# A change to a kernel

A Trainium2 kernel in raw Bass. Each change is traced through the code before it is run; then its result is given, and at the end why.

## The inputs

The reference program's inputs, by name, type and shape:

~~~text
L0_attn_x: float32 [16, 256, 128]
L0_attn_W_re0: float32 [128, 64]
L0_attn_b_re0: float32 [64]
L0_attn_W_im0: float32 [128, 64]
L0_attn_b_im0: float32 [64]
L0_attn_W_re1: float32 [128, 64]
L0_attn_b_re1: float32 [64]
L0_attn_W_im1: float32 [128, 64]
L0_attn_b_im1: float32 [64]
L0_attn_W_gate: float32 [128, 128]
L0_attn_b_gate: float32 [128]
L0_ffn_Wg: float32 [128, 8]
L0_ffn_bg: float32 [8]
L0_ffn_W1: float32 [8, 128, 512]
L0_ffn_W2: float32 [8, 512, 128]
L0_ffn_W3: float32 [8, 128, 512]
~~~

## The kernel

This version passes the check below. Parts that the changes do not touch are left out, as marked.

~~~python
from contextlib import ExitStack
import numpy as np
import concourse.bass as bass
import concourse.mybir as mybir
F32 = mybir.dt.float32
F32R = mybir.dt.float32r
BF16 = mybir.dt.bfloat16
I32 = mybir.dt.int32
U32 = mybir.dt.uint32
ALU = mybir.AluOpType
ACT = mybir.ActivationFunctionType
X = mybir.AxisListType.X
P = 128
B, S, D = 16, 256, 128
TOK = B * S
NT = TOK // P
E, K, HID = 8, 2, 512
NC = HID // P
SC = 2
DP = D // SC
UW = 2 * SC * DP
GT = 8
NG = NT // GT
GB = GT // 2
HT4 = GT // 2
ROWS = K * GT
ROW = D + 1
REG = TOK + 2 * P
IDLE = E * REG
CT = 4
CHUNKS = NT // CT
EC = 3 * NC
EW = EC * P
DUMP = K * TOK
EPS = 1e-5
LOWEST = -3.0e38
R_VALS = np.linspace(0.999, 0.9, SC)
TH_VALS = np.linspace(0.01, 1.0, SC)
MOST = K * TOK // P + E - 1
SURE = [-(-(K * GT * P * (g + 1) - E * (P - 1)) // P) for g in range(NG - 1)]
FULL = [min(n, 34) for n in SURE]
PAIRS, REST = (MOST - FULL[-1] - (E - 1)) // 2, E
PHASE = [b - a for a, b in zip([0] + FULL, FULL)] + [PAIRS, REST]
WIDTH = [1] * (NG - 1) + [2, 1]
OPENS = [sum(PHASE[:g]) for g in range(NG + 1)]
UNITS = [w for n, w in zip(PHASE, WIDTH) for _ in range(n)]
J = len(UNITS)
TILE = [sum(UNITS[:j]) for j in range(J)]
TILES = sum(UNITS)
TURN, YB = 12, 8
FIRST_PAIR, WEIGHTS = OPENS[NG - 1], 3
def phase_of(j):
    return max(g for g in range(NG + 1) if OPENS[g] <= j)
def mixing_tables():
    blocks = np.zeros((P, SC, 2, 2, P), np.float64)
    sums = np.zeros((2, SC, S), np.float64)
    lag = np.arange(P)[None, :] - np.arange(P)[:, None]
    for i in range(SC):
        a = complex(np.complex64(float(R_VALS[i]) * np.exp(1j * float(TH_VALS[i]))))
        powers = float(np.float32(1.0 - float(R_VALS[i]))) * np.exp(np.log(a) * np.arange(S))
        for part, f in enumerate((powers.real, -powers.imag)):
            blocks[:, i, part, 0] = np.where(lag >= 0, f[np.maximum(lag, 0)], 0.0)
            blocks[:, i, part, 1] = f[lag + P]
            sums[part, i] = np.cumsum(f)
    return blocks.reshape(P, -1).astype(np.float32), sums.reshape(2, -1).astype(np.float32)
STEPS = {
    0: (("turn", 0),), 1: (("gate", 0),), 2: (("back", 0),), 3: (("project", 1, 0),), 4: (("project", 1, 2),),
    5: (("tokens", 2, 0),), 6: (("mix", 1, 0), ("tokens", 2, 1)), 7: (("logits", 2), ("mix", 1, 1)),
    9: (("turn", 1),), 10: (("places", 2), ("gate", 1)), 11: (("back", 1),), 12: (("count", 2),),
    13: (("project", 2, 0),), 14: (("project", 2, 2),), 15: (("mix", 2, 0),), 16: (("tokens", 3, 0),),
    17: (("mix", 2, 1), ("tokens", 3, 1)), 18: (("logits", 3),), 20: (("turn", 2),), 21: (("places", 3), ("gate", 2)),
    22: (("back", 2),), 23: (("count", 3),), 24: (("project", 3, 0),), 25: (("project", 3, 2),),
    27: (("mix", 3, 0),), 28: (("mix", 3, 1),), 30: (("turn", 3),), 31: (("gate", 3),), 32: (("back", 3),),
}
STATS_AT = {2: 0, 3: 10}
NORM_AT = {2: 4, 3: 14}
ROUTE_AT = {2: 8, 3: 19}
ROWS_AT = {2: 11, 3: 22}
SCATTER_AT = {2: 12, 3: 23}
PLAN_AT = {1: 3, 2: 14, 3: 25, 4: 31}
REST_AT = {0: 0, 1: 7, 2: 18, 3: 29}
ROWS_EACH, SCATTER_EACH, EACH = 2, 2, 2
HALF = ROWS // 2
ROUTE_STEPS, PLAN_STEPS, REST_STEPS = 20, 16, 6
CHOSEN, PAUSE = 17, 14
Y_EARLY = 3
WARM = 52
SPLIT, LAID = (0, 1, 2, 4, 3, 6), (5, 7)
PLACE = (0, 1, 2, 3, 0, 1, 2, 0)
X_LOAD_AT, XN_STORE_AT = {3: 8}, {2: 8, 3: 18}
TAIL_AT = {52: 0, 53: 1, 54: 2, 55: 3}
def steps_after(t):
    return STEPS.get(t, ())
def sent_down(j):
    if UNITS[j] == 1:
        return [j - 1] if j and UNITS[j - 1] == 2 else [j - 2] if j > 1 and UNITS[j - 2] == 1 else []
    return [j - 2, j - 1] if UNITS[j - 1] == 1 else [j - 1]
def build(nc, x, w_re0, b_re0, w_im0, b_im0, w_re1, b_re1, w_im1, b_im1, w_gate, b_gate,
          w_g, b_g, w1, w2, w3, mix, mix_sums, out):
    rows_dram = nc.dram_tensor("rows_dram", (IDLE + 2 * P, ROW), F32).ap()
    y_dram = nc.dram_tensor("y_dram", (K * TOK, D), F32).ap()
    xn_dram = nc.dram_tensor("xn_dram", (TOK, D), F32).ap()
    x_tiles = x.rearrange("b (h p) d -> p (b h) d", p=P)
    out_tiles = out.rearrange("b (h p) d -> p (b h) d", p=P)
    xn_tiles = xn_dram.rearrange("(p n) d -> p n d", p=P)
    y_tiles = y_dram.rearrange("(s p n) d -> p s n d", p=P, s=K)
    w_proj, b_proj = (w_re0, w_im0, w_re1, w_im1), (b_re0, b_im0, b_re1, b_im1)
    ctx = ExitStack()
    with ctx:
        def sb(name, shape, dt):
            return ctx.enter_context(nc.sbuf_tensor(name, shape, dt))
        def sem(name):
            return ctx.enter_context(nc.semaphore(name))
        ew = sb("ew", [P, E * EC, 2, P], F32R)
        pair = ew[:].rearrange("p c s d -> p (c s d)")[:, 0:K * NT * D].bitcast(F32).rearrange(
            "p (s n d) -> p s n d", s=K, d=D)
        stage = sb("stage", [P, 2 * EW], F32)
        silu = stage[:, 0:2 * HID].rearrange("p (k w) -> p k w", k=2)
        hid = stage[:, 2 * HID:4 * HID].rearrange("p (k w) -> p k w", k=2)
        y = stage[:, 4 * HID:6 * HID].rearrange("p (k d) -> p k d", d=D)
        pair_sum = stage[:, 0:4 * HID].rearrange("p (k w) -> p k w", w=HID)
        silu2 = stage[:, 4 * HID:6 * HID].rearrange("p (k w) -> p k w", w=HID)
        WB = 4
        gated = sb("gated", [P, NT, D], F32)
# ... lines 125 to 132 left out
        tanh_t = gated[:].rearrange("p (n i) d -> p n (i d)", i=HT4)
        ident = sb("ident", [P, P], F32)
        minus_r = sb("minus_r", [P, P], F32R)
        ones_bf = sb("ones_bf", [P, P], BF16)
        before = sb("before", [P, P], BF16)
# ... lines 138 to 142 left out
        PW = UW + E
# ... lines 144 to 150 left out
        tables = gated[:].rearrange("p i d -> p (i d)")
        ew_raw = [stage[:, 0:EW], stage[:, EW:2 * EW], tables[:, NT * D - EW:],
                  early[:, 2 * GT:4 * GT].rearrange("p i d -> p (i d)")[:, 0:EW]]
        ones, tables = tables[:, 0:P], tables[:, P:]
# ... lines 155 to 165 left out
        NW = 2 * NC * 2 * P
# ... lines 167 to 173 left out
        gap, turn_w = sb("gap", [P, GT], F32), sb("turn_w", [P, GT], F32)
        weight = sb("weight", [P, K, GT], F32)
        mask, prefix = sb("mask", [P, E, GT + 1], BF16), sb("prefix", [P, E, GT + 1], BF16)
        position = sb("position", [P, E, GT], F32)
        picked = sb("picked", [P, K, GT, E], F32)
        NMAX = max(PHASE)
        plan = sb("plan", [1, 2 * J + E], I32)
        steps = sb("steps", [1, NMAX], F32)
        count, avail, tile_end, jump, used, taken, hop = (
            sb(n, [1, E], F32) for n in ("count", "avail", "tile_end", "jump", "used", "taken", "hop"))
        base = sb("base", [1, 1], F32)
        padded, tiles_i, left_i, units_i = (sb(n, [1, E], I32) for n in ("padded", "tiles_i", "left_i", "units_i"))
        passed = sb("passed", [1, NMAX, E], F32)
        plan_f, plan_g = sb("plan_f", [1, 2, NMAX], F32), sb("plan_g", [1, NMAX], F32)
        row = sb("row", [P, TURN, ROW], F32)
        rt_hi, rt_lo = sb("row_t_hi", [P, 2 * P], F32R), sb("row_t_lo", [P, 2 * P], F32R)
        hid_t = sb("hid_t", [P, 4, HID], F32R)
        hid_t_lo = xt_hi_lo[:].rearrange("p s h d -> p (s h) d")
        banks = [ctx.enter_context(nc.psum_tensor(f"bank{i}", [P, 512], F32)) for i in range(8)]
        y_bank, rt_bank = banks[3], banks[4][:, 0:2 * P]
        xt_bank = [(banks[6], banks[0]), (banks[6], banks[7]), (banks[7], banks[7]), (banks[7], banks[7])]
        route_bank = [banks[4]] + [banks[7]] * (NG - 1)
        logits_at = [b[:, 0:2 * GT * E] for b in route_bank]
        pos_at = [b[:, 2 * GT * E:3 * GT * E] for b in route_bank]
        count_at = [b[:, 3 * GT * E:3 * GT * E + E] for b in route_bank]
        h_bank = ht_bank = gate_bank = banks[5:7]
        u_bank = [banks[0:4]] + [(banks[5], banks[6], banks[5], banks[6])] * (NG - 1)
        PAIRS = (2, 3, 0, 1)
        consts_in, proj_in, mix_in = sem("consts_in"), sem("proj_in"), sem("mix_in")
        filled, made = sem("filled"), sem("made")
        split_hi, split_lo = sem("split_hi"), sem("split_lo")
        mix_hi_done, mix_lo_done = sem("mix_hi_done"), sem("mix_lo_done")
        hb_ready, hb_done = sem("hb_ready"), sem("hb_done")
        x_first, x_in = sem("x_first"), [sem(f"x_in{k}") for k in range(2)]
        w_in = [sem(f"w_in{k}") for k in range(WB)]
        w_hi_done, w_lo_done = sem("w_hi_done"), sem("w_lo_done")
        w_hi_laid, lay_ready, w_laid = sem("w_hi_laid"), sem("lay_ready"), sem("w_laid")
        xn_out = [sem(f"xn_out{k}") for k in range(2)]
        stats_done, moments_done, var_done = sem("stats_done"), sem("moments_done"), sem("var_done")
        rstd_done, nmr_done = sem("rstd_done"), sem("nmr_done")
        xn_done = [sem(f"xn_done{k}") for k in range(2)]
        xt_ready, xt_hi_done, xt_lo_done = sem("xt_ready"), sem("xt_hi_done"), sem("xt_lo_done")
        logits_ready, route = sem("logits_ready"), sem("route")
        gap_done, turn_w_done, weight_done = sem("gap_done"), sem("turn_w_done"), sem("weight_done")
        prefix_done, pos_ready, idx_done = sem("prefix_done"), sem("pos_ready"), sem("idx_done")
        carry_done, count_ready, count_seen = sem("carry_done"), sem("count_ready"), sem("count_seen")
        ids_done, row_done = sem("ids_done"), sem("row_done")
        sent = [[sem(f"sent{q}_{half}") for half in range(2)] for q in range(NG)]
        planning, planned, pad_out = sem("planning"), sem("planned"), sem("pad_out")
        u_ready, u_hi_done, u_lo_done = sem("u_ready"), sem("u_hi_done"), sem("u_lo_done")
        h_ready, h_done = sem("h_ready"), sem("h_done")
        ht_ready, ht_hi_done, ht_lo_done = sem("ht_ready"), sem("ht_hi_done"), sem("ht_lo_done")
        gate_ready, tanh_done = sem("gate_ready"), sem("tanh_done")
        tanh_ready, gated_done = sem("tanh_ready"), sem("gated_done")
        standing_in = [sem(f"standing_in{k}") for k in range(WEIGHTS)]
        row_in = [sem(f"row_in{k}") for k in range(TURN)]
        y_out = [sem(f"y_out{k}") for k in range(TURN)]
        rt_ready, rt_hi_done, rt_lo_done = sem("rt_ready"), sem("rt_hi_done"), sem("rt_lo_done")
        a_ready, silu_done = sem("a_ready"), sem("silu_done")
        c_ready, hid_done = sem("c_ready"), sem("hid_done")
        hidt_ready, hidt_hi_done, hidt_lo_done = sem("hidt_ready"), sem("hidt_hi_done"), sem("hidt_lo_done")
        y_ready, y_done = sem("y_ready"), sem("y_done")
        tail_in, stored = sem("tail_in"), sem("stored")
        pair_in = [sem(f"pair_in{c}") for c in range(CHUNKS)]
        pair_sum_done, sum_ready, silu2_done = sem("pair_sum_done"), sem("sum_ready"), sem("silu2_done")
        prod_done, res_done = sem("prod_done"), sem("res_done")
        N_CONSTS = 8
        PARTS = len(TAIL_AT)
        PART = NT // PARTS
        block = ctx.enter_context(nc.Block())
        def chunk_of(t, c):
            return t[:, c * CT:(c + 1) * CT, :].rearrange("p i d -> p (i d)")
        flat = ew[:].rearrange("p c s d -> p (c s d)")
        def turning(j):
            n = UNITS[:j].count(2) % 2
            return banks[2 * n], banks[2 - 2 * n]
        def bank_of(j, half):
            return turning(j)[0] if half else banks[1]
        def hidden(j, half):
            t = TILE[j] + half
            if UNITS[j] == 2:
                return hid_t[:, t % 4], hid_t_lo[:, t % 4]
            return hid_t[:, t % 2], hid_t[:, 2 + t % 2]
        def row_turn(j):
            return sum(TILE[i] % TURN == TILE[j] % TURN for i in range(j))
        def loaded(eng, first, n, most):
            return nc.values_load_multi_w_load_instructions(
                plan[0:1, first:first + n], engines=[eng], min_val=0, max_val=most,
                skip_runtime_bounds_check_because="the plan is clamped to this range on the chip")[1]
        def all_results_out(eng):
            for k in range(TURN):
                eng.wait_ge(y_out[k], 16 * ((TILES - 1 - k) // TURN + 1))
        def load_pair(eng, c):
            eng.dma_start(pair[:, :, c * CT:(c + 1) * CT, :], y_tiles[:, :, c * CT:(c + 1) * CT, :]
                          ).then_inc(pair_in[c], 16)
        @block.sync
        def _(sp):
            def normed(q):
                for half in range(2):
                    sp.wait_ge(xn_done[half], HT4 * (q + 1))
            def tokens(q):
                if q > 1:
                    normed(q - 1 if q > 2 else 0)
                    sp.wait_ge(w_lo_done, SPLIT.index(3) + 1)
                first = 0 if q else HT4
                sp.dma_start(x_of[q][:, first:], x_tiles[:, q * GT + first:(q + 1) * GT, :]
                             ).then_inc(x_in[q % 2], 16)
            def weights(e):
                k = PLACE[e]
                if k == 3:
                    normed(0)
                if e >= WB:
                    sp.wait_ge(w_lo_done, SPLIT.index(max(d for d in range(e) if PLACE[d] == k)) + 1)
                for m, w in enumerate((w1, w3)):
                    sp.dma_start(ew_raw[k][:, m * HID:(m + 1) * HID], w[e]).then_inc(w_in[k], 16)
                sp.dma_start(ew_raw[k][:, 2 * HID:EW].rearrange("p (c d) -> p c d", c=NC),
                             w2[e].rearrange("(c p) d -> p c d", p=P)).then_inc(w_in[k], 16)
            def store_normed(q):
                normed(q)
                sp.dma_start(xn_tiles[:, q * GT:(q + 1) * GT, :], xn[q % 2]).then_inc(xn_out[q % 2], 16)
# ... lines 294 to 312 left out
            def tiles_at(start, n):
                return rows_dram[bass.ds(start, n * P), :].rearrange("(t p) w -> p t w", p=P)
# ... lines 315 to 374 left out
        def _(pool):
            pool.memset(ones, 1.0).then_inc(filled, 1)
            pool.memset(half_power[:], -0.5).then_inc(filled, 1)
            pool.wait_ge(filled, 2)
            pool.affine_select(out=ident[:], in_=ones, compare_op=ALU.is_equal, fill=0.0, base=0,
                               pattern=[[-1, P]], channel_multiplier=1).then_inc(made, 1)
            def inverse_deviation(q):
                pool.wait_ge(var_done, q + 1)
                if q:
                    for half in range(2):
                        pool.wait_ge(xn_done[half], HT4 * q)
                pool.tensor_tensor(rstd[:], var_eps[:], half_power[:], ALU.pow).then_inc(rstd_done, 1)
            def row_ids(q, half):
                n = half * HALF
                if q:
                    pool.wait_ge(sent[q - 1][half], 16 * HALF)
                pool.iota(rows[:, n:n + HALF, D].bitcast(U32), [[1, GT // 2], [TOK, K]], base=q * GT + n // K,
                          channel_multiplier=NT).then_inc(ids_done, 1)
# ... lines 393 to 458 left out
        def _(act):
# ... lines 460 to 466 left out
            act.activation(proj_hi[:], proj_raw[:, 0:UW], ACT.Copy).then_inc(split_hi, 1)
            def weights_hi(e):
                act.wait_ge(w_in[PLACE[e]], 48 * (PLACE[:e].count(PLACE[e]) + 1))
                act.activation(ew[:, e * EC:(e + 1) * EC, 0], ew_raw[PLACE[e]].rearrange("p (c d) -> p c d", c=EC),
                               ACT.Copy).then_inc(w_hi_done, 1)
            def weights_laid(e):
                for m in range(3):
                    act.wait_ge(lay_ready, 3 * LAID.index(e) + m + 1)
                    at = e * EC + m * NC
                    act.activation(ew[:, at:at + NC, 1], banks[m][:].rearrange("p (c d) -> p c d", c=NC),
                                   ACT.Copy).then_inc(w_laid, 1)
            def normed(q, half):
                act.wait_ge(nmr_done, q + 1)
                if q > 1 and half == 0:
                    act.wait_ge(xn_out[q % 2], q // 2 * 16)
                for i in range(half * HT4, (half + 1) * HT4):
                    act.activation(xn[q % 2][:, i], x_of[q][:, i], ACT.Identity, bias=nmr[:, i:i + 1],
                                   scale=rstd[:, i:i + 1]).then_inc(xn_done[half], 1)
            def tokens_hi(q, half):
                act.wait_ge(xt_ready, q * 2 + half + 1)
                act.activation(xt_hi[:, half], xt_bank[q][half][:], ACT.Copy).then_inc(xt_hi_done, 1)
            def projection_hi(q, first):
                for n in range(first, first + 2):
                    act.wait_ge(u_ready, q * NC + n + 1)
                    p = PAIRS[n]
                    act.activation(u_hi[:, 2 * p:2 * p + 2], u_bank[q][n][:].rearrange("p (i d) -> p i d", i=2),
                                   ACT.Copy).then_inc(u_hi_done, 1)
            def h_hi(q):
                for half in range(2):
                    act.wait_ge(ht_ready, q * 2 + half + 1)
                    act.activation(ht_hi[:, half], ht_bank[half][:], ACT.Copy).then_inc(ht_hi_done, 1)
            def gate_tanh(q):
                for half in range(2):
                    act.wait_ge(gate_ready, q * 2 + half + 1)
                    if q == 0:
                        act.wait_ge(split_lo, 4)
                        act.wait_ge(mix_lo_done, 1)
                    act.activation(tanh_t[:, 2 * q + half], gate_bank[half][:], ACT.Tanh, scale=0.5, bias=gbias[:]
                                   ).then_inc(tanh_done, 1)
            def turning_weight(q):
                act.wait_ge(gap_done, q + 1)
                act.activation(turn_w[:], gap[:], ACT.Tanh, scale=0.5).then_inc(turn_w_done, 1)
            def weighted_rows(q, first, end):
                if first == 0:
                    act.wait_ge(weight_done, q * 2 + 2)
                for n in range(first, end):
                    if q and n % HALF == 0:
                        act.wait_ge(sent[q - 1][n // HALF], 16 * HALF)
                    i, slot = n // K, n % K
                    act.activation(rows[:, n, 0:D], xn[q % 2][:, i], ACT.Copy,
                                   scale=weight[:, slot, i:i + 1]).then_inc(row_done, 1)
            def other_tables_hi():
                act.wait_ge(consts_in, 16 * N_CONSTS)
                act.activation(gate_hi[:], gate_raw, ACT.Copy).then_inc(split_hi, 1)
                act.wait_ge(made, 1)
                act.activation(minus_r[:], ident[:], ACT.Copy, scale=-1.0).then_inc(split_hi, 1)
                act.wait_ge(mix_in, 16)
                act.activation(mix_hi, mix_raw, ACT.Copy).then_inc(mix_hi_done, 1)
                act.wait_ge(hb_ready, 1)
                act.activation(h_bias[:].rearrange("p t d -> p (t d)"), h_bank[0][:, 0:2 * D], ACT.Copy
                               ).then_inc(hb_done, 1)
            normed(0, 1)
            tokens_hi(0, 0)
            tokens_hi(0, 1)
            weights_hi(0)
            other_tables_hi()
            weights_hi(1)
            normed(1, 0)
            turning_weight(0)
            weighted_rows(0, 0, 4)
            normed(1, 1)
            weighted_rows(0, 4, 8)
            projection_hi(0, 0)
            tokens_hi(1, 0)
            tokens_hi(1, 1)
            weights_hi(2)
            weighted_rows(0, 8, ROWS)
            weights_hi(4)
            projection_hi(0, 2)
            weights_hi(3)
            turning_weight(1)
            weights_hi(6)
            weighted_rows(1, 0, HALF)
            weights_laid(5)
            weights_laid(7)
            def after_step(name, q, *part):
                if name == "tokens":
                    tokens_hi(q, *part)
                elif name == "project":
                    projection_hi(q, *part)
                elif name == "turn":
                    h_hi(q)
                elif name == "gate":
                    gate_tanh(q)
            def row_hi(j):
                n = UNITS[j] * P
                act.wait_ge(rt_ready, j + 1)
                act.activation(rt_hi[:, 0:n], rt_bank[:, 0:n], ACT.Copy).then_inc(rt_hi_done, 1)
            def silu_of(t, bank):
                act.wait_ge(a_ready, t + 1)
                if t >= 2:
                    act.wait_ge(hid_done, t - 1)
                act.activation(silu[:, t % 2], bank[:], ACT.Silu).then_inc(silu_done, 1)
            def hidden_hi(j):
                for half in range(UNITS[j]):
                    t = TILE[j] + half
                    if UNITS[j] == 2:
                        if j == FIRST_PAIR and half == 0:
                            act.wait_ge(y_ready, j)
                        act.wait_ge(hid_done, t + 1)
                    else:
                        act.wait_ge(hidt_ready, UNITS[:j + 1].count(1))
                    act.activation(hidden(j, half)[0], (bank_of(j, half) if UNITS[j] == 2 else turning(j)[1])[:],
                                   ACT.Copy).then_inc(hidt_hi_done, 1)
            def spread(t):
                if t == 0:
                    weighted_rows(1, HALF, ROWS)
                for q, at in ROUTE_AT.items():
                    if t == at + 1:
                        turning_weight(q)
                for q, at in NORM_AT.items():
                    if at <= t < at + 2:
                        normed(q, t - at)
                for q, at in ROWS_AT.items():
                    if at <= t < at + ROWS // ROWS_EACH:
                        weighted_rows(q, (t - at) * ROWS_EACH, (t - at + 1) * ROWS_EACH)
# ... lines 593 to 610 left out
                        row_hi(j + 1)
                    if alone:
                        hidden_hi(j - 1)
                    spread(t)
            hidden_hi(J - 1)
            all_results_out(act)
            for c in range(1, CHUNKS, 2):
                load_pair(act, c)
            for c in range(CHUNKS):
                act.wait_ge(sum_ready, c + 1)
                if c >= 2:
                    act.wait_ge(prod_done, c - 1)
                act.activation(silu2[:, c % 2], banks[c][:], ACT.Silu).then_inc(silu2_done, 1)
        @block.vector
        def _(dve):
            def statistics(q, first, end):
                for i in range(first, end):
                    if i == (0 if q else HT4):
                        dve.wait_ge(x_in[q % 2], q // 2 * 16 + 16)
                    dve.bn_stats(stats[:, i], x_of[q][:, i]).then_inc(stats_done, 1)
            def means(q):
                dve.wait_ge(stats_done, q * GT + GT)
                for i in range(GT):
                    dve.bn_aggr(moments[:, q % 2, i], stats[:, i]).then_inc(moments_done, 1)
            def variance(q):
                dve.wait_ge(moments_done, q * GT + GT)
                dve.tensor_scalar(var_eps[:], moments[:, q % 2, :, 1], EPS, None, ALU.add).then_inc(var_done, 1)
            def shift_of_mean(q):
                dve.wait_ge(rstd_done, q + 1)
                if q:
                    dve.wait_ge(xn_done[1], HT4 * q)
                    if q > 1:
                        dve.wait_ge(xn_done[0], HT4 * q)
                dve.scalar_tensor_tensor(out=nmr[:], in0=moments[:, q % 2, :, 0], scalar=-1.0, in1=rstd[:],
                                         op0=ALU.mult, op1=ALU.mult).then_inc(nmr_done, 1)
            def weights_lo(e):
                dve.wait_ge(w_hi_done, SPLIT.index(e) + 1)
                dve.tensor_tensor(ew[:, e * EC:(e + 1) * EC, 1], ew_raw[PLACE[e]].rearrange("p (c d) -> p c d", c=EC),
                                  ew[:, e * EC:(e + 1) * EC, 0].bitcast(F32), ALU.subtract
                                  ).then_inc(w_lo_done, 1)
            def weights_hi(e):
                dve.wait_ge(w_in[PLACE[e]], 48 * (PLACE[:e].count(PLACE[e]) + 1))
                dve.tensor_copy(ew[:, e * EC:(e + 1) * EC, 0], ew_raw[PLACE[e]].rearrange("p (c d) -> p c d", c=EC)
                                ).then_inc(w_hi_laid, 1)
            def tokens_lo(q, half):
                dve.wait_ge(xt_hi_done, q * 2 + half + 1)
                dve.tensor_tensor(xt_lo[:, half], xt_bank[q][half][:], xt_hi[:, half].bitcast(F32),
                                  ALU.subtract).then_inc(xt_lo_done, 1)
            def projection_lo(q, first):
                for n in range(first, first + 2):
                    dve.wait_ge(u_hi_done, q * NC + n + 1)
                    p = PAIRS[n]
                    dve.tensor_tensor(u_lo[:, 2 * p:2 * p + 2], u_bank[q][n][:].rearrange("p (i d) -> p i d", i=2),
                                      u_hi[:, 2 * p:2 * p + 2].bitcast(F32), ALU.subtract).then_inc(u_lo_done, 1)
            def h_out(q, tb):
                if q == 0 and tb == 0:
                    dve.wait_ge(hb_done, 1)
                dve.wait_ge(h_ready, q * 2 + tb + 1)
                if q and tb == 0:
                    dve.wait_ge(gated_done, q * 2)
                    dve.wait_ge(ht_ready, q * 2)
                if q == 0:
                    dve.wait_ge(w_lo_done, SPLIT.index(3) + 1)
                dve.tensor_tensor(h.rearrange("p (b t) d -> p t b d", t=2)[:, tb],
                                  h_bank[tb][:].rearrange("p (b d) -> p b d", b=GB),
                                  h_bias[:, tb].unsqueeze(1).broadcast_to([P, GB, D]), ALU.add).then_inc(h_done, 1)
            def h_lo(q):
                for half in range(2):
                    dve.wait_ge(ht_hi_done, q * 2 + half + 1)
                    dve.tensor_tensor(ht_lo[:, half], ht_bank[half][:], ht_hi[:, half].bitcast(F32),
                                      ALU.subtract).then_inc(ht_lo_done, 1)
            def gated_out(q):
                for half in range(2):
                    dve.wait_ge(tanh_ready, q * 2 + half + 1)
                    dve.scalar_tensor_tensor(
                        out=gated[:, q * GT + half * HT4:q * GT + (half + 1) * HT4, :].rearrange("p i d -> p (i d)"),
                        in0=gate_bank[half][:], scalar=1.0,
                        in1=h[:, half * HT4:(half + 1) * HT4].rearrange("p i d -> p (i d)"),
                        op0=ALU.add, op1=ALU.mult).then_inc(gated_done, 1)
            chained, done = [0], [0]
            def chain(ins):
                ins.then_inc(route, 1)
                chained[0] += 1
# ... lines 694 to 760 left out
            def then(ins):
                ins.then_inc(planning, 1)
                done[0] += 1
            def planning_step(g, n):
                units, at, width = PHASE[g], OPENS[g], float(WIDTH[g] * P)
                if g == NG and n < 3:
                    return
                if n > 0:
                    dve.wait_ge(planning, done[0])
                ps = passed[:, 0:units]
                if n == 0:
                    dve.wait_ge(count_ready, g + 1)
                    then(dve.tensor_copy(count[:], count_at[g][0:1, :]))
                elif n == 1:
                    dve.sem_inc(count_seen, 1)
                    then(dve.tensor_scalar(padded[:], count[:], float(P - 1 if g == NG - 1 else 0), None, ALU.add))
                elif n == 2:
                    then(dve.tensor_scalar(tiles_i[:], padded[:], 7, None, ALU.arith_shift_right))
                elif n == 3:
                    then(dve.tensor_tensor(left_i[:], tiles_i[:], used[:], ALU.subtract))
                elif n == 4:
                    then(dve.tensor_scalar(units_i[:], left_i[:], WIDTH[g] - 1, None, ALU.arith_shift_right))
                elif n == 5:
                    then(dve.tensor_copy(avail[:], units_i[:]))
                elif n == 6:
                    then(dve.tensor_tensor_scan(tile_end[:], keep_sum[0:1, 0, 1:E + 1], avail[:], 0.0,
                                                ALU.mult, ALU.add))
                elif n == 7:
                    then(dve.scalar_tensor_tensor(out=jump[:], in0=avail[:], scalar=-width, in1=hop[:],
                                                  op0=ALU.mult, op1=ALU.add))
                elif n == 8:
                    then(dve.tensor_tensor(ps, steps[:, 0:units].unsqueeze(2).broadcast_to([1, units, E]),
                                           tile_end[:].unsqueeze(1).broadcast_to([1, units, E]), ALU.is_ge))
                elif n == 9:
                    then(dve.tensor_reduce(plan_f[:, 1, 0:units], ps, X, ALU.add))
                elif n == 10:
                    then(dve.tensor_tensor(ps, ps, jump[:].unsqueeze(1).broadcast_to([1, units, E]), ALU.mult))
                elif n == 11:
                    then(dve.tensor_reduce(plan_f[:, 0, 0:units], ps, X, ALU.add))
                elif n == 12:
                    then(dve.scalar_tensor_tensor(out=plan_g[:, 0:units], in0=steps[:, 0:units], scalar=width,
                                                  in1=plan_f[:, 0, 0:units], op0=ALU.mult, op1=ALU.add))
                elif n == 13:
                    dve.tensor_scalar(plan[:, at:at + units], plan_g[:, 0:units], base[:], float(IDLE),
                                      ALU.add, ALU.min).then_inc(planned, 1)
                elif n == 14:
                    dve.tensor_scalar(plan[:, J + at:J + at + units], plan_f[:, 1, 0:units], float(E - 1),
                                      float(2 * EW), ALU.min, ALU.mult).then_inc(planned, 1)
                elif g == NG - 1:
                    dve.tensor_tensor(plan[:, 2 * J:], count[:], region[0:1, :], ALU.add).then_inc(planned, 1)
            def plan_rest(g, n):
                if n == 0:
# ... lines 813 to 833 left out
            for i in range(HT4):
                dve.tensor_scalar(xn[0][:, i], x_in_sb[:, i], moments[:, 0, i, 0:1], rstd[:, i:i + 1],
                                  ALU.subtract, ALU.mult).then_inc(xn_done[0], 1)
            dve.wait_ge(split_hi, 2)
            dve.tensor_tensor(route_hi_lo[:, E:2 * E], proj_raw[:, UW:PW],
                              route_hi_lo[:, 0:E].bitcast(F32), ALU.subtract).then_inc(split_lo, 1)
            statistics(1, 0, 4)
            tokens_lo(0, 0)
            tokens_lo(0, 1)
            dve.tensor_tensor(proj_lo[:], proj_raw[:, 0:UW], proj_hi[:].bitcast(F32), ALU.subtract
                              ).then_inc(split_lo, 1)
            statistics(1, 4, GT)
            means(1)
            variance(1)
            dve.wait_ge(made, 9)
            for n in range(ROUTE_STEPS):
                routing(0, n)
                if n == 8:
                    shift_of_mean(1)
            weights_lo(0)
            weights_lo(1)
            projection_lo(0, 0)
            tokens_lo(1, 0)
            tokens_lo(1, 1)
            weights_lo(2)
            dve.wait_ge(consts_in, 16 * N_CONSTS)
            dve.tensor_scalar(gbias[:], gbias_raw, 0.5, None, ALU.mult).then_inc(split_lo, 1)
            dve.wait_ge(split_hi, 3)
            dve.tensor_tensor(gate_lo[:], gate_raw, gate_hi[:].bitcast(F32), ALU.subtract).then_inc(split_lo, 1)
            dve.wait_ge(mix_hi_done, 1)
            dve.tensor_tensor(mix_lo, mix_raw, mix_hi.bitcast(F32), ALU.subtract).then_inc(mix_lo_done, 1)
            weights_lo(4)
            projection_lo(0, 2)
            for n in range(CHOSEN):
                routing(1, n)
            weights_lo(3)
            weights_hi(5)
            for n in range(CHOSEN, ROUTE_STEPS):
                routing(1, n)
            h_out(0, 0)
            h_out(0, 1)
            for n in range(PLAN_STEPS):
                planning_step(0, n)
            weights_hi(7)
            weights_lo(6)
            def after_step(name, q, *part):
                if name == "tokens":
                    tokens_lo(q, *part)
                elif name == "project":
                    projection_lo(q, *part)
                elif name == "mix":
                    h_out(q, *part)
                elif name == "turn":
                    h_lo(q)
                elif name == "back":
                    gated_out(q)
            def small_step(t, s):
                for n in range(s * EACH, (s + 1) * EACH):
                    for q, at in ROUTE_AT.items():
                        step = (t - at) * 4 * EACH + n
                        if step >= CHOSEN:
                            step = max(step - PAUSE, CHOSEN) if step >= CHOSEN + PAUSE else ROUTE_STEPS
                        if 0 <= step < ROUTE_STEPS:
                            routing(q, step)
                    for g, at in PLAN_AT.items():
                        if 0 <= (t - at) * 4 * EACH + n < PLAN_STEPS:
                            planning_step(g, (t - at) * 4 * EACH + n)
                    for g, at in REST_AT.items():
                        if 0 <= (t - at) * 4 * EACH + n < REST_STEPS:
                            plan_rest(g, (t - at) * 4 * EACH + n)
                if s == 3 and t + 1 in NORM_AT.values():
                    shift_of_mean(next(q for q, at in NORM_AT.items() if at == t + 1))
            def spread(t):
                for q, at in STATS_AT.items():
                    if at <= t < at + 2:
                        statistics(q, (t - at) * HT4, (t - at + 1) * HT4)
                    elif t == at + 2:
                        means(q)
                        variance(q)
            def row_lo(j):
                n = UNITS[j] * P
                dve.wait_ge(rt_hi_done, j + 1)
                dve.tensor_tensor(rt_lo[:, 0:n], rt_bank[:, 0:n], rt_hi[:, 0:n].bitcast(F32), ALU.subtract
                                  ).then_inc(rt_lo_done, 1)
            def multiplied(t, bank, to):
                dve.wait_ge(silu_done, t + 1)
                dve.wait_ge(c_ready, t + 1)
                dve.tensor_tensor(to, bank[:], silu[:, t % 2], ALU.mult).then_inc(hid_done, 1)
            def hidden_lo(j):
                for half in range(UNITS[j]):
                    t = TILE[j] + half
                    dve.wait_ge(hidt_hi_done, t + 1)
                    hi, lo = hidden(j, half)
                    dve.tensor_tensor(lo, (bank_of(j, half) if UNITS[j] == 2 else turning(j)[1])[:], hi.bitcast(F32),
                                      ALU.subtract).then_inc(hidt_lo_done, 1)
            def results(j):
                n, at = UNITS[j], TILE[j] % YB
                dve.wait_ge(y_ready, j + 1)
                for t in range(TILE[j] - YB, TILE[j] - YB + n):
                    if t >= 0:
                        dve.wait_ge(y_out[t % TURN], t // TURN * 16 + 16)
                dve.tensor_reduce(y[:, at:at + n], y_bank[:, 0:n * 2 * D].rearrange("p (t a d) -> p t d a", t=n, a=2),
                                  X, ALU.add).then_inc(y_done, 1)
            row_lo(0)
            for j in range(J):
# ... lines 939 to 960 left out
                else:
                    multiplied(t, banks[1], hid[:, t % 2])
                    small_step(t, 0)
                    if j + 1 < J:
# ... lines 965 to 976 left out
            def pair_added(c):
                dve.wait_ge(pair_in[c], 16)
                dve.tensor_tensor(pair_sum[:, c // 2], chunk_of(pair[:, 0], c), chunk_of(pair[:, 1], c), ALU.add
                                  ).then_inc(pair_sum_done, 1)
# ... lines 981 to 991 left out
        def _(pe):
            def product(to, lhs, rhs, first=True, last=True):
                (a_hi, a_lo), (b_hi, b_lo) = lhs, rhs
                pe.matmul(to, a_hi, b_hi, start=first, stop=False, skip_group_check=True)
                pe.matmul(to, a_hi, b_lo, start=False, stop=False, skip_group_check=True)
                return pe.matmul(to, a_lo, b_hi, start=False, stop=last, skip_group_check=True)
            def tokens_t(q, half):
                pe.wait_ge(xn_done[half], HT4 * (q + 1))
                if q:
                    pe.wait_ge(xt_lo_done, 2 * q + (half if q > 1 else 0))
                if q > 1:
                    pe.wait_ge(idx_done, q)
                    pe.wait_ge(count_seen, q)
                for i in range(HT4):
                    t = pe.transpose(xt_bank[q][half][:, i * P:(i + 1) * P], xn[q % 2][:, half * HT4 + i], ident[:])
                t.then_inc(xt_ready, 1)
            def group_logits(q):
                if q == 0:
                    pe.wait_ge(split_lo, 1)
                pe.wait_ge(xt_lo_done, 2 * q + 2)
                for i in range(GT):
                    half, at = i // HT4, (i % HT4) * P
                    to = logits_at[q][:, 2 * i * E:2 * (i + 1) * E]
                    pe.matmul(to, xt_hi[:, half, at:at + P], route_hi_lo[:], start=True, stop=False,
                              skip_group_check=True)
                    mm = pe.matmul(to[:, 0:E], xt_lo[:, half, at:at + P], route_hi_lo[:, 0:E], start=False,
                                   stop=True, skip_group_check=True)
                mm.then_inc(logits_ready, 1)
            def places(q):
                pe.wait_ge(prefix_done, q + 1)
                to = pos_at[q].rearrange("p (e i) -> p e i", e=E)
                pe.matmul(to, before[:], mask[:, :, 1:GT + 1], start=True, stop=False, skip_group_check=True)
                pe.matmul(to, ones_bf[:], prefix[:, :, 0:GT], start=False, stop=True, skip_group_check=True
                          ).then_inc(pos_ready, 1)
            def count_rows(q):
                pe.wait_ge(carry_done, q + 1)
                pe.matmul(count_at[q], ones_bf[:], mask[:, :, 0], start=True, stop=True, skip_group_check=True
                          ).then_inc(count_ready, 1)
            def projection(q, first):
                if q == 0:
                    pe.wait_ge(split_lo, 2)
                for n in range(first, first + 2):
                    p = PAIRS[n]
                    if q and n < 2:
                        pe.wait_ge(gated_done, 2 * (q - 1) + n + 1)
                    elif q:
                        pe.wait_ge(u_lo_done, NC * q + n - 1)
                    for i in (2 * p, 2 * p + 1):
                        half, at = i // HT4, (i % HT4) * P
                        mm = product(u_bank[q][n][:, (i % 2) * UW:(i % 2 + 1) * UW],
                                     (xt_hi[:, half, at:at + P], xt_lo[:, half, at:at + P]),
                                     (proj_hi[:], proj_lo[:]))
                    mm.then_inc(u_ready, 1)
            def bias_of_h():
                pe.wait_ge(consts_in, 16 * N_CONSTS)
                for tb in range(2):
                    for i in range(SC):
                        mm = pe.matmul(h_bank[0][:, tb * D + i * DP:tb * D + (i + 1) * DP],
                                       sums[:, i * S + tb * P:i * S + (tb + 1) * P],
                                       pbias[:, i * DP:(i + 1) * DP], start=True, stop=True)
                mm.then_inc(hb_ready, 1)
            def mixing(q, tb):
                if q == 0 and tb == 0:
                    pe.wait_ge(mix_lo_done, 1)
                    pe.wait_ge(hb_done, 1)
                if q == 0 and tb == 1:
                    pe.wait_ge(xt_lo_done, 4)
                pe.wait_ge(u_lo_done, (q + 1) * NC)
                halves = [(0, 1), (1, 0)] if tb else [(0, 0)]
                for i in range(SC):
                    to = h_bank[tb][:].rearrange("p (b s c) -> p b s c", b=GB, s=SC)[:, :, i]
                    terms = [(src, blk, part) for src, blk in halves for part in range(2)]
                    for n, (src, blk, part) in enumerate(terms):
                        at = ((i * 2 + part) * 2 + blk) * P
                        col = (i * 2 + part) * DP
                        v = [t.rearrange("p (b t) c -> p t b c", t=2)[:, src, :, col:col + DP]
                             for t in (u_hi, u_lo)]
                        mm = product(to, (mix_hi[:, at:at + P], mix_lo[:, at:at + P]), v,
                                     n == 0, n == len(terms) - 1)
                mm.then_inc(h_ready, 1)
            def h_t(q):
                pe.wait_ge(h_done, q * 2 + 2)
                for half in range(2):
                    for i in range(HT4):
                        t = pe.transpose(ht_bank[half][:, i * P:(i + 1) * P], h[:, half * HT4 + i], ident[:])
                    t.then_inc(ht_ready, 1)
            def gate(q):
                if q == 0:
                    pe.wait_ge(split_lo, 4)
                for half in range(2):
                    pe.wait_ge(ht_lo_done, q * 2 + half + 1)
                    product(gate_bank[half][:], (gate_hi[:], gate_lo[:]), (ht_hi[:, half], ht_lo[:, half])
                            ).then_inc(gate_ready, 1)
            def tanh_back(q):
                for half in range(2):
                    pe.wait_ge(tanh_done, q * 2 + half + 1)
                    for i in range(HT4):
                        t = pe.transpose(gate_bank[half][:, i * P:(i + 1) * P],
                                         tanh_t[:, 2 * q + half, i * P:(i + 1) * P], ident[:])
                    t.then_inc(tanh_ready, 1)
            def step(name, q, *part):
                if name == "tokens":
                    tokens_t(q, *part)
                elif name == "logits":
                    group_logits(q)
                elif name == "places":
                    places(q)
                elif name == "count":
                    count_rows(q)
                elif name == "project":
                    projection(q, *part)
                elif name == "mix":
                    mixing(q, *part)
                elif name == "turn":
                    h_t(q)
                elif name == "gate":
                    gate(q)
                elif name == "back":
                    tanh_back(q)
            def low_parts(e):
                n = LAID.index(e)
                pe.wait_ge(w_hi_laid, n + 1)
                if n == 0:
                    pe.wait_ge(u_lo_done, NC)
                    pe.wait_ge(split_hi, 4)
                else:
                    pe.wait_ge(w_laid, 3 * n)
                for m in range(3):
                    pe.matmul(banks[m][:], ident[:], ew_raw[PLACE[e]][:, m * HID:(m + 1) * HID], start=True, stop=False,
                              skip_group_check=True)
                    at = e * EC + m * NC
                    pe.matmul(banks[m][:].rearrange("p (c d) -> p c d", c=NC), minus_r[:], ew[:, at:at + NC, 0],
                              start=False, stop=True, skip_group_check=True).then_inc(lay_ready, 1)
            pe.wait_ge(made, 1)
            for n in range(WARM):
                pe.transpose(banks[3][:, 0:P], ident[:], ident[:])
            tokens_t(0, 0)
            tokens_t(0, 1)
            bias_of_h()
            group_logits(0)
            projection(0, 0)
            pe.wait_ge(made, 9)
            places(0)
            count_rows(0)
            projection(0, 2)
            tokens_t(1, 0)
            tokens_t(1, 1)
            group_logits(1)
            mixing(0, 0)
            mixing(0, 1)
            places(1)
            low_parts(5)
            count_rows(1)
            low_parts(7)
            def transpose_row(j):
                pe.wait_ge(row_in[TILE[j] % TURN], 16 * row_turn(j) + 16)
                if j:
                    pe.wait_ge(rt_lo_done, j)
                else:
                    pe.wait_ge(count_seen, 1)
                for i in range(UNITS[j]):
                    mm = pe.transpose(rt_bank[:, i * P:(i + 1) * P], row[:, TILE[j] % TURN + i, 0:D], ident[:])
                mm.then_inc(rt_ready, 1)
            def chunks(col, c):
                w = flat[:, bass.ds(col + 2 * c * P, 2 * NC * P)].rearrange("p (c s d) -> p c s d", s=2, d=P)
                return w[:, :, 0], w[:, :, 1]
            def second_bank_free(j):
                if j and UNITS[j - 1] == 1:
                    pe.wait_ge(hid_done, TILE[j])
                elif j:
                    pe.wait_ge(hidt_lo_done, TILE[j] - 1)
            def up(j, col):
                a_bank = turning(j)[0]
                if j:
                    pe.wait_ge(silu_done, TILE[j])
                for c, bank, ready in ((0, a_bank, a_ready), (NC, banks[1], c_ready)):
                    if c:
                        second_bank_free(j)
                    hi, lo = chunks(col, c)
                    to = bank[:].rearrange("p (c d) -> p c d", c=NC)
                    pe.matmul(to, rt_hi[:, 0:P], hi, start=True, stop=False)
                    pe.matmul(to, rt_lo[:, 0:P], hi, start=False, stop=False)
                    pe.matmul(to, rt_hi[:, 0:P], lo, start=False, stop=True).then_inc(ready, 1)
            def up_turned(w, first, bank):
                for i in range(2):
                    hi, lo = (w[:, (2 * (first + i) + s) * P:(2 * (first + i) + s + 1) * P] for s in range(2))
                    to = bank[:, i * 2 * P:(i + 1) * 2 * P]
                    pe.matmul(to, hi, rt_hi[:], start=True, stop=False, skip_group_check=True)
                    pe.matmul(to, hi, rt_lo[:], start=False, stop=False, skip_group_check=True)
                    mm = pe.matmul(to, lo, rt_hi[:], start=False, stop=True, skip_group_check=True)
                return mm
            def up_half(j, half):
# ... lines 1184 to 1186 left out
                if half == 0:
# ... lines 1188 to 1190 left out
                    second_bank_free(j)
                    up_turned(w, NC, banks[1]).then_inc(c_ready, 1)
                else:
                    pe.wait_ge(hidt_lo_done, t)
# ... lines 1195 to 1197 left out
            def transpose_hidden(j):
                t, bank = TILE[j], turning(j)[1]
                pe.wait_ge(hid_done, t + 1)
                pe.wait_ge(hidt_lo_done, t)
                for c in range(NC):
                    mm = pe.transpose(bank[:, c * P:(c + 1) * P], hid[:, t % 2, c * P:(c + 1) * P], ident[:])
                mm.then_inc(hidt_ready, 1)
            def down(j, col):
# ... lines 1206 to 1220 left out
            transpose_row(0)
            pe.wait_ge(w_lo_done, E - len(LAID))
            pe.wait_ge(w_laid, 3 * len(LAID))
            columns = []
            def column(j):
                columns.extend(loaded(mybir.EngineType.PE, J + j, 1, (E - 1) * 2 * EW))
# ... lines 1227 to 1256 left out
            def lay(values, c, first=False, last=False):
                return pe.matmul(banks[c][:], ident[:], values, start=first, stop=last, skip_group_check=True)
            pe.wait_ge(y_done, J)
            pe.wait_ge(gated_done, 2 * NG)
# ... lines 1261 to 1271 left out
_INS = ["L0_attn_x", "L0_attn_W_re0", "L0_attn_b_re0", "L0_attn_W_im0", "L0_attn_b_im0", "L0_attn_W_re1",
        "L0_attn_b_re1", "L0_attn_W_im1", "L0_attn_b_im1", "L0_attn_W_gate", "L0_attn_b_gate", "L0_ffn_Wg",
        "L0_ffn_bg", "L0_ffn_W1", "L0_ffn_W2", "L0_ffn_W3"]
def kernel(**inputs):
# ... lines 1276 to 1281 left out
    args = [nc.dram_tensor(name, a.shape, mybir.dt.from_np(a.dtype), kind="ExternalInput").ap()
            for name, a in arrays.items()]
    args.append(nc.dram_tensor("out", (B, S, D), F32, kind="ExternalOutput").ap())
# ... lines 1285 to 1288 left out
~~~

## The check

Each version is built for the chip and then run in the instruction-level simulator with its race detector on. The run must end, and the outputs must be finite and agree with the reference within bounds. A version can fail by a data race, a semaphore race, a deadlock, NaN or inf, wrong values, a read of memory that it has not written, or a refusal by the build. The simulator fills memory that was never written with NaN and refuses most reads of bytes that still belong to an earlier tile. The race detector takes semaphore waits and drains, with what follows from them, as order. Queue order serves between TensorE's matmuls and transposes, except in the row-tile case below; on another engine it does not order a compute instruction's write after an earlier compute instruction's read, whatever the distance. It also counts as data races, when nothing orders them, two engines on one PSUM bank and 32-partition quadrant, reads included; two matmuls from different row tiles of one tiling mode into one bank and quadrant; and two Pool instructions in which different Q7 cores both read or both write the same 16 partitions, the cores being counted from each operand's start partition. A wait on an engine's compute instruction covers its earlier compute instructions. Most reads of SBUF or PSUM bytes last written under another tensor's name are refused, padding included.

## Change 1, to the kernel above

~~~diff
--- before.py
+++ after.py
@@ -85,7 +85,8 @@
 CHOSEN, PAUSE = 17, 14
 Y_EARLY = 3
 WARM = 52
-SPLIT, LAID = (0, 1, 2, 4, 3, 6), (5, 7)
+BUSY = (9, 14, 12, 22, 30)
+HI, SPLIT, LAID = (0, 1, 2, 4, 3, 5, 6, 7), (0, 1, 2, 4, 3, 6), (5, 7)
 PLACE = (0, 1, 2, 3, 0, 1, 2, 0)
 X_LOAD_AT, XN_STORE_AT = {3: 8}, {2: 8, 3: 18}
 TAIL_AT = {52: 0, 53: 1, 54: 2, 55: 3}
@@ -207,7 +208,7 @@
         x_first, x_in = sem("x_first"), [sem(f"x_in{k}") for k in range(2)]
         w_in = [sem(f"w_in{k}") for k in range(WB)]
         w_hi_done, w_lo_done = sem("w_hi_done"), sem("w_lo_done")
-        w_hi_laid, lay_ready, w_laid = sem("w_hi_laid"), sem("lay_ready"), sem("w_laid")
+        lay_ready, w_laid = sem("lay_ready"), sem("w_laid")
         xn_out = [sem(f"xn_out{k}") for k in range(2)]
         stats_done, moments_done, var_done = sem("stats_done"), sem("moments_done"), sem("var_done")
         rstd_done, nmr_done = sem("rstd_done"), sem("nmr_done")
@@ -544,8 +545,10 @@
             weights_hi(4)
             projection_hi(0, 2)
             weights_hi(3)
+            weights_hi(5)
             turning_weight(1)
             weights_hi(6)
+            weights_hi(7)
             weighted_rows(1, 0, HALF)
             weights_laid(5)
             weights_laid(7)
@@ -644,14 +647,10 @@
                 dve.scalar_tensor_tensor(out=nmr[:], in0=moments[:, q % 2, :, 0], scalar=-1.0, in1=rstd[:],
                                          op0=ALU.mult, op1=ALU.mult).then_inc(nmr_done, 1)
             def weights_lo(e):
-                dve.wait_ge(w_hi_done, SPLIT.index(e) + 1)
+                dve.wait_ge(w_hi_done, HI.index(e) + 1)
                 dve.tensor_tensor(ew[:, e * EC:(e + 1) * EC, 1], ew_raw[PLACE[e]].rearrange("p (c d) -> p c d", c=EC),
                                   ew[:, e * EC:(e + 1) * EC, 0].bitcast(F32), ALU.subtract
                                   ).then_inc(w_lo_done, 1)
-            def weights_hi(e):
-                dve.wait_ge(w_in[PLACE[e]], 48 * (PLACE[:e].count(PLACE[e]) + 1))
-                dve.tensor_copy(ew[:, e * EC:(e + 1) * EC, 0], ew_raw[PLACE[e]].rearrange("p (c d) -> p c d", c=EC)
-                                ).then_inc(w_hi_laid, 1)
             def tokens_lo(q, half):
                 dve.wait_ge(xt_hi_done, q * 2 + half + 1)
                 dve.tensor_tensor(xt_lo[:, half], xt_bank[q][half][:], xt_hi[:, half].bitcast(F32),
@@ -867,15 +866,13 @@
             for n in range(CHOSEN):
                 routing(1, n)
             weights_lo(3)
-            weights_hi(5)
             for n in range(CHOSEN, ROUTE_STEPS):
                 routing(1, n)
+            weights_lo(6)
+            for n in range(PLAN_STEPS):
+                planning_step(0, n)
             h_out(0, 0)
             h_out(0, 1)
-            for n in range(PLAN_STEPS):
-                planning_step(0, n)
-            weights_hi(7)
-            weights_lo(6)
             def after_step(name, q, *part):
                 if name == "tokens":
                     tokens_lo(q, *part)
@@ -1069,6 +1066,9 @@
                         mm = product(to, (mix_hi[:, at:at + P], mix_lo[:, at:at + P]), v,
                                      n == 0, n == len(terms) - 1)
                 mm.then_inc(h_ready, 1)
+            def busy(n):
+                for _ in range(n):
+                    pe.transpose(banks[4][:, 3 * P:4 * P], ident[:], ident[:])
             def h_t(q):
                 pe.wait_ge(h_done, q * 2 + 2)
                 for half in range(2):
@@ -1110,7 +1110,7 @@
                     tanh_back(q)
             def low_parts(e):
                 n = LAID.index(e)
-                pe.wait_ge(w_hi_laid, n + 1)
+                pe.wait_ge(w_hi_done, HI.index(e) + 1)
                 if n == 0:
                     pe.wait_ge(u_lo_done, NC)
                     pe.wait_ge(split_hi, 4)
@@ -1123,26 +1123,30 @@
                     pe.matmul(banks[m][:].rearrange("p (c d) -> p c d", c=NC), minus_r[:], ew[:, at:at + NC, 0],
                               start=False, stop=True, skip_group_check=True).then_inc(lay_ready, 1)
             pe.wait_ge(made, 1)
-            for n in range(WARM):
-                pe.transpose(banks[3][:, 0:P], ident[:], ident[:])
+            busy(WARM)
             tokens_t(0, 0)
             tokens_t(0, 1)
+            busy(BUSY[0])
             bias_of_h()
             group_logits(0)
             projection(0, 0)
+            busy(BUSY[1])
             pe.wait_ge(made, 9)
             places(0)
             count_rows(0)
             projection(0, 2)
             tokens_t(1, 0)
             tokens_t(1, 1)
+            busy(BUSY[2])
             group_logits(1)
+            busy(BUSY[3])
             mixing(0, 0)
             mixing(0, 1)
             places(1)
             low_parts(5)
             count_rows(1)
             low_parts(7)
+            busy(BUSY[4])
             def transpose_row(j):
                 pe.wait_ge(row_in[TILE[j] % TURN], 16 * row_turn(j) + 16)
                 if j:
~~~

### Trace

1. The hunks in order.
- Constants: `BUSY = (9, 14, 12, 22, 30)`, and `HI` is the order of high-part conversions.
- Semaphores: `w_hi_laid` is dropped.
- ACT: `weights_hi(5)` and `weights_hi(7)` are added. They read `ew_raw[1]` and `ew_raw[0]`, write `ew[..., 0]` and increment `w_hi_done`.
- DVE: `weights_lo` waits by `HI.index`. The DVE `weights_hi` is removed, with its waits on `w_in`.
- DVE order: `weights_lo(6)` and the planning steps of phase 0 now come before `h_out(0, ...)`.
- PE: `busy(n)` transposes `ident` into `banks[4][:, 3 * P:4 * P]`. `low_parts` waits on `w_hi_done`. The warm-up moves from bank 3 to bank 4, and five more bursts are inserted.

2. Is the numbering of `w_hi_done` consistent? The ACT calls run 0, 1, 2, 4, 3, 5, 6, 7, which is `HI`. `weights_lo(0)` waits for 1, `weights_lo(4)` for 4, `weights_lo(3)` for 5 and `weights_lo(6)` for 7. `low_parts(5)` waits for 6 and `low_parts(7)` for 8. Only ACT increments this semaphore. The DVE order 0, 1, 2, 4, 3, 6 still matches `SPLIT`, so the loads' waits on `w_lo_done` keep their meaning. The counts close.

3. Can the new ACT conversions stall for ever?
- Expert 5 has place 1. Its load waits for `w_lo_done >= 2`, which comes after `weights_lo(1)`. `w_in[1]` must reach 48 * 2 = 96.
- Expert 6 has place 2. Its load waits for `w_lo_done >= 3`.
- Expert 7 has place 0. The latest earlier user is 4, so its load waits for `SPLIT.index(4) + 1 = 4`, and `w_in[0]` must reach 144.
- Between 5 and 6, ACT does `turning_weight(1)`, which needs `gap_done >= 2`. That comes from the DVE routing of group 1, ahead of `weights_lo(6)` in the DVE order. `routing` is left out, but its calls precede that wait.

No printed edge makes DVE wait on ACT work that waits on later DVE work. No cycle appears.

4. Is the raw data of 5 and 7 safe for the PE? `low_parts(5)` reads `ew_raw[1]` and `ew[:, at:at + NC, 0]`. ACT waited for `w_in[1]` at 96 before the conversion that makes `w_hi_done` 6, so the PE wait carries the load too. For 7 the same holds through `w_in[0]` at 144. `weights_hi(7)` overwrites nothing in `ew_raw`, and the load of 7 followed `weights_lo(4)`, which itself followed the ACT read. Both operands are ordered.

5. Are the transposes themselves legal? `ident` is F32, the output slice is F32 with 128 columns, at columns 384 to 511, inside one 2 KiB bank. `made >= 1` is waited for first. Nothing reads what the bursts write in these columns, and logits, places and counts occupy columns 0 to 127, 128 to 191 and 192 to 199. The values of those columns are not overwritten. `has_written` bits are cleared bank-wide by a transpose marked as first, but no burst falls between two matmuls of one group: `places(0)` completes both of its matmuls without a burst inside. Values are unharmed.

6. Which other engine uses bank 4 while a burst runs? `route_bank = [banks[4]] + ...`, so group 0's logits, places and count are all in bank 4. The first warm-up and `busy(BUSY[0])` precede `group_logits(0)`, when no reader of bank 4 has started. These two close.

7. `busy(BUSY[1])`: the PE order is `group_logits(0)` (its last matmul raises `logits_ready` to 1), then `projection(0, 0)`, then 14 transposes into bank 4, then `pe.wait_ge(made, 9)` and `places(0)` with its `prefix_done` wait. The only wait between the logits and the burst is `split_lo >= 2`, raised by the `proj_lo` subtraction. DVE issues that before its `for n in range(ROUTE_STEPS): routing(0, n)` loop. `routing` is left out, but the logits it works on exist only in bank 4, and the PE's order against that work first comes with `prefix_done`, after the burst. So the reader of the logits may be in bank 4 while these transposes write it. Different columns do not help: the Trainium skill's PSUM page says any two engines in one bank and quadrant collide, whatever the addresses.

8. A case resting only on printed lines: `planning_step(0, 0)` does `dve.wait_ge(count_ready, g + 1)` and `tensor_copy(count[:], count_at[g][0:1, :])`, a DVE read of bank 4, partition 0, quadrant 0. On the PE, `count_rows(0)` gives `count_ready` 1, and later `busy(BUSY[4])` writes 30 transposes over all 128 partitions of bank 4. Is that burst ordered after the copy? The signal for this is `dve.sem_inc(count_seen, 1)`, and the first PE wait on it is `pe.wait_ge(count_seen, 1)` in `transpose_row(0)`, issued after the burst.

9. Do other PE waits cover it? `count_rows(1)` waits for `carry_done >= 2`, from group 1's routing, issued before the planning steps. `low_parts(7)` waits for `w_hi_done >= 8` and `w_laid >= 3`. ACT reaches these through `w_in[0]` (whose load needs `w_lo_done >= 4`) and `weight_done >= 4` for `weighted_rows(1, 0, HALF)`. None of them needs a planning step. In the other direction, the copy waits only on earlier PE work: `count_ready` 1 and whatever group 1's routing awaited, at most `places(1)` or `count_rows(1)`. Neither follows the fifth burst. Write and read stay unordered.

10. Bursts 3 and 4 may have the same exposure to group 0's position reads, unless the hidden waits of `routing` cover it. The move of `h_out` touches banks 5 and 6 only; `h_ready` is raised before the PE reaches `low_parts`, and no PE wait before the row loop needs `h_done`. That move closes.

11. Weighing: the weight reordering holds. The fault is the choice of bank 4 for filler transposes after group 0's routing results live there. The `count_at[0]` copy against the fifth burst is unordered on printed lines, and the second burst against the logits reads is met earlier. The forecast is a PSUM bank conflict between PE and DVE reported as a data race.

Verdict before the run: it fails with a data race (chance of passing: 5 in 100).

### Result

The version failed with a data race.

~~~text
PsumBankConflict: PSUM bank conflict (core 0): DVE READ(bank4) and the earlier PE WRITE(bank4) both use PSUM bank 4, partitions 0-31, and nothing orders them: the earlier instruction is PE instruction #107 and engine DVE is only synchronized with PE instructions through #89.
Prior Instruction I-3676 :  PE Matmult out=[dt.float32@bank4_set+384:[[512, 128], [1, 128]]] in=[dt.float32@ident_set:[[128, 128], [1, 128]], dt.float32@ident_set:[[128, 128], [1, 128]]] start_tensor_calc=True stop_tensor_calc=True is_transpose=True tile_size=(128, 128) tile_position=(0, 0) 
Current Instruction I-2292 : DVE TensorTensor wait:S[logits_ready]>=1 out=[dt.float32@logits_set:[[64, 128], [1, 64]]] in=[dt.float32@bank4_set:[[512, 128], [16, 8], [1, 8]], dt.float32@g_bias_set:[[8, 128], [0, 8], [1, 8]]] op=AluOpType.add  update:S[route]++1
~~~

## Trying a fix

Step 7 found it: by count, PE #89 is the last matmul of `group_logits(0)`, whose `logits_ready` releases the DVE add, and #107 is the sixth transpose of `busy(BUSY[1])`. Every burst needs a bank whose readers the PE has already awaited; steps 8 to 10 name the later exposures.

~~~diff
--- before.py
+++ after.py
@@ -1067,7 +1067,7 @@
                                      n == 0, n == len(terms) - 1)
                 mm.then_inc(h_ready, 1)
-            def busy(n):
+            def busy(n, bank=banks[3]):
                 for _ in range(n):
-                    pe.transpose(banks[4][:, 3 * P:4 * P], ident[:], ident[:])
+                    pe.transpose(bank[:, 3 * P:4 * P], ident[:], ident[:])
             def h_t(q):
                 pe.wait_ge(h_done, q * 2 + 2)
@@ -1138,7 +1138,7 @@
             tokens_t(1, 0)
             tokens_t(1, 1)
-            busy(BUSY[2])
+            busy(BUSY[2], banks[5])
             group_logits(1)
-            busy(BUSY[3])
+            busy(BUSY[3], banks[5])
             mixing(0, 0)
             mixing(0, 1)
~~~

Bank 3 has no reader until `projection(0, 2)`, and `u_lo_done` at 4 frees it before the fifth burst. Bursts three and four use bank 5: `tokens_t(1, 0)` waits for `xn_done[0]` at 8, whose ACT increments follow the read of `h_bias`, and `mixing(0, 0)` writes it only later. No wait or count changes. The left-out lines, or a hidden fault in the reordered weights, remain the risk, a modest one. Chance of passing: 88 in 100.

The patched version passed the check.

The pass confirms the cure: the bursts stay, each in a bank whose printed readers the PE has awaited, with no added wait. "the read of `h_bias`" should be ACT's read of bank 5, which writes `h_bias`. No hunk was tested alone, so the moves of the last three bursts are argued from the code only, and the patched version was not run on a chip.

## Why change 1 failed

The rule is that of the Trainium skill's PSUM page: two engines on one bank and 32-partition quadrant at the same time collide, at any columns. Before the change the warm-up used bank 3, and the next printed PE write to bank 4 after `group_logits(0)` came in `places(0)`, after `prefix_done`, likely behind the logits read. On a chip, accesses that coincide raise `PSUM_COLLISION` and can return wrong logits; whether these coincide is not run.

The trace in hindsight. The forecast was right, and step 7 decided it, although it inferred the reader, since `routing` is left out; the result supplies that reader.

Step 9's list of waits is incomplete: `weighted_rows(1, 0, HALF)` also waits for `sent[0][0]` at `16 * HALF`, and the lines that raise it are left out. So the second fault of steps 8 and 9, the `count_at[0]` copy against the fifth burst, does not rest on printed lines alone, and no run showed it; in the patched version that burst writes bank 3.

Step 10's doubt is unfounded for burst 4: `group_logits(1)`, just before it, waits for `xt_lo_done` at 4, which DVE raises in `tokens_lo(1, 1)`, after all of its `routing(0, n)` calls, so group 0's position reads are over. For burst 3 the doubt rested on `routing` and stays unsettled for the failing version; the patched version has both in bank 5. The pass agrees with steps 2 to 4 on the unchanged weight reordering.

To carry over. When filler transposes are added or moved to another PSUM bank, list every read and write by another engine in any column of that bank, on the same 32-partition quadrants, and find for each the wait that orders it before or after the burst; unused columns give no protection.
